# A change to a kernel

A Trainium2 kernel in Tile. Each change is traced through the code before it is run; then its result is given, and at the end why.

## The inputs

From the reference program:

~~~python
kernel_name = 'mk_adaln_d1_jaxref_r4_c5a041'
~~~

The reference program's inputs, by name, type and shape:

~~~text
L0_attn_x: float32 [16, 512, 256]
L0_attn_ln1_w: float32 [256]
L0_attn_ln1_b: float32 [256]
L0_attn_ln2_w: float32 [256]
L0_attn_ln2_b: float32 [256]
L0_attn_m1_W_in: float32 [1024, 256]
L0_attn_m1_conv_w: float32 [512, 4]
L0_attn_m1_conv_b: float32 [512]
L0_attn_m1_W_xp: float32 [144, 512]
L0_attn_m1_W_dt: float32 [512, 16]
L0_attn_m1_dt_b: float32 [512]
L0_attn_m1_A_log: float32 [512, 64]
L0_attn_m1_D: float32 [512]
L0_attn_m1_W_out: float32 [256, 512]
L0_attn_m2_W_in: float32 [1024, 256]
L0_attn_m2_conv_w: float32 [512, 4]
L0_attn_m2_conv_b: float32 [512]
L0_attn_m2_W_xp: float32 [144, 512]
L0_attn_m2_W_dt: float32 [512, 16]
L0_attn_m2_dt_b: float32 [512]
L0_attn_m2_A_log: float32 [512, 64]
L0_attn_m2_D: float32 [512]
L0_attn_m2_W_out: float32 [256, 512]
L0_ffn_w1_w: float32 [1024, 256]
L0_ffn_w1_s: float32 [1024]
L0_ffn_w2_w: float32 [1024, 256]
L0_ffn_w2_s: float32 [1024]
L0_ffn_h1_w: float32 [1024, 1024]
L0_ffn_h1_s: float32 [1024]
L0_ffn_h2_w: float32 [1024, 1024]
L0_ffn_h2_s: float32 [1024]
L0_ffn_w3_w: float32 [256, 1024]
L0_ffn_w3_s: float32 [256]
L0_c: float32 [16, 256]
L0_wmod: float32 [256, 1536]
~~~

## The kernel

This version passes the check below. Parts that the changes do not touch are left out, as marked.

~~~python
from contextlib import ExitStack
import concourse.bass as bass
import concourse.tile as tile
from concourse import mybir
from concourse._compat import with_exitstack
from concourse.masks import make_identity
F32 = mybir.dt.float32
F32R = mybir.dt.float32r
AF = mybir.ActivationFunctionType
ALU = mybir.AluOpType
PSUM = bass.MemoryType.PSUM
DRAM = bass.MemoryType.DRAM
EPS = 1e-5
LN_SET = "natural_log_exp_and_others"
LOG = []
ORDERED = (mybir.EngineType.PE, mybir.EngineType.Activation, mybir.EngineType.DVE, mybir.EngineType.Pool)
class _Timed:
    PRICE = {"V": (0.065, 1.04e-3), "S": (0.055, 0.833e-3), "G": (0.1, 2.2e-3)}
    def __init__(self, eng, name, clk):
        self.eng, self.name, self.clk = eng, name, clk
    def __getattr__(self, attr):
        fn = getattr(self.eng, attr)
        if self.name == "T":
            return fn
        def call(*args, **kw):
            if args and hasattr(args[0], "shape") and len(args[0].shape) > 1:
                n = 1
                for d in args[0].shape[1:]:
                    n *= d
                fix, per = self.PRICE[self.name]
                self.clk[self.name] += fix + per * n
            elif attr == "preload_act_table_set":
                self.clk[self.name] += 2.6
            return fn(*args, **kw)
        return call
def _check(tc, alog, ws, wr, flag):
    nc = tc.nc
    V, S, G, T = nc.vector, nc.scalar, nc.gpsimd, nc.tensor
    P = 128
    with tc.tile_pool(name="kp", bufs=1) as kp, tc.tile_pool(name="kw", bufs=3) as kw, \
            tc.tile_pool(name="kps", bufs=1, space=PSUM) as kps:
        n = len(ws)
        bad = kp.tile([P, n + 2], F32, name="kbad")
        ones = kp.tile([P, 1], F32, name="kones")
        G.memset(ones, 1.0)
        for s in range(2):
            al = kp.tile([P, 256], F32, name=f"kal{s}")
# ... lines 48 to 50 left out
        for i, w in enumerate(ws):
            t = kw.tile([P, 2048], F32, tag="kw", name=f"kw{i}")
# ... lines 53 to 56 left out
            h = kw.tile([P, 2048], F32R, tag="kh", name=f"kh{i}")
# ... lines 58 to 61 left out
        pb = kps.tile([1, n + 2], F32, name="kpb")
        T.matmul(pb, ones, bad, start=True, stop=True)
        r = kp.tile([1, n + 2], F32, name="kr")
        V.tensor_copy(r, pb)
        m = kp.tile([1, 1], F32, name="km")
# ... lines 67 to 69 left out
def adaln_mamba_kernel(tc, x, cT, wmod, lnw, w_in, convp, w_x, w_dt, alog, w_out,
                       f1, f2, fh1, fh2, f3, fs, s3, sel, bmask, half, out):
    nc = tc.nc
    with tc.tile_pool(name="fp", bufs=1) as fp, tc.tile_pool(name="wrp", bufs=1, space=DRAM) as wrp:
        flag = fp.tile([1, 1], mybir.dt.int32, name="flag")
        ws = [f1, f2, fh1[0:2], fh1[2:4], fh1[4:6], fh1[6:8], fh2[0:2], fh2[2:4], fh2[4:6], fh2[6:8], f3]
        wr = [wrp.tile([128, 2048], F32, name=f"wr{i}") for i in range(len(ws))]
# ... lines 77 to 85 left out
def _block(ctx, tc, wr, x, cT, wmod, lnw, w_in, convp, w_x, w_dt, alog, w_out,
# ... lines 87 to 89 left out
    V, S, G, T = (_Timed(e, n, clk) for e, n in ((nc.vector, "V"), (nc.scalar, "S"), (nc.gpsimd, "G"), (nc.tensor, "T")))
    dma = nc.sync.dma_start
    fast = wr is not None
    X = "f" if fast else "g"
    B, L, D = x.shape
    P = 128
    E, N = 512, 64
    NQ = 4
    NR = B // NQ
    CH = 32
    NCH = L // CH
    HALF = NCH // 2
    HID = 1024
    NM = HID // P
    WD = F32R if fast else F32
    NP = 2 if fast else 1
    ctx.enter_context(tc.manual_schedule(engines=set(ORDERED)))
    cp = ctx.enter_context(tc.tile_pool(name=X + "cp", bufs=1))
    p1 = ctx.enter_context(tc.tile_pool(name=X + "p1", bufs=1))
    p2 = ctx.enter_context(tc.tile_pool(name=X + "p2", bufs=2))
    p3 = ctx.enter_context(tc.tile_pool(name=X + "p3", bufs=3))
    ps1 = ctx.enter_context(tc.tile_pool(name=X + "ps1", bufs=1, space=PSUM))
    psw = ctx.enter_context(tc.tile_pool(name=X + "psw", bufs=1, space=PSUM))
    dr1 = ctx.enter_context(tc.tile_pool(name=X + "dr1", bufs=1, space=DRAM))
    dr4 = ctx.enter_context(tc.tile_pool(name=X + "dr4", bufs=4, space=DRAM))
    def wk(nm):
        return psw.tile([P, 512], F32, tag="wk", name=nm)
    ident = cp.tile([P, P], F32, name="ident")
    make_identity(nc, ident)
    S.preload_act_table_set(LN_SET)
    lnb = cp.tile([P, 4, D], F32, name="lnb")
    dma(lnb, lnw[None].broadcast_to([P, 4, D]))
    s3b = cp.tile([P, D], F32, name="s3b")
    dma(s3b, s3[None].broadcast_to([P, D]))
    fsb = cp.tile([P, 4, NM], F32, name="fsb")
    dma(fsb, fs)
    cvp, amat = [], []
    wdt = cp.tile([64, E], F32, name="wdt")
    for s in range(2):
        def ld(nm, src, shape):
            t_ = cp.tile(shape, F32, name=f"{nm}{s}")
            dma(t_, src)
            return t_
        dma(wdt[32 * s : 32 * s + 17], w_dt[s])
        cvp.append(ld("cvp", convp[s], [P, 6, 4]))
        na = 1 if fast else 256
        a_ = ld("amat", alog[s][:, 0:na], [P, na])
        S.activation(a_, a_, AF.Exp)
        V.tensor_scalar(a_, a_, -1.0, None, ALU.mult)
        amat.append(a_)
    hib = cp.tile([P, 2], F32, name="hib")
    dma(hib, half)
    selr = cp.tile([P, 4, 4, P], F32R, name="selr")
    for s in range(2):
        self_ = p2.tile([P, 2, 4, P], F32, tag="fw", name=f"self{s}")
        dma(self_, sel[:, 2 * s : 2 * s + 2])
        dst = selr[:, 2 * s : 2 * s + 2].rearrange("p a b c -> p (a b) c")
        src = self_.rearrange("p a b c -> p (a b) c")
        if fast:
            pa = wk(f"pa{s}")
            T.matmul(pa[:, 0:P], amat[s].broadcast_to([P, P]), ident, start=True, stop=True)
            ah = p2.tile([P, P], F32R, tag="sp", name=f"ah{s}")
            al = p1.tile([P, P], F32, tag="ll", name=f"al{s}")
            V.tensor_copy(ah, pa[:, 0:P])
            V.tensor_tensor(al, pa[:, 0:P], ah.bitcast(F32), ALU.subtract)
            V.tensor_scalar(al, al, hib[:, 1:2], None, ALU.mult)
            V.scalar_tensor_tensor(ah, ah.bitcast(F32), hib[:, 0:1], al, ALU.mult, ALU.add)
            V.tensor_tensor(dst, src, ah.bitcast(F32)[:, None, :].broadcast_to([P, 8, P]), ALU.mult)
        else:
            V.tensor_scalar(dst, src, hib[:, 0:1], None, ALU.mult)
    bm = cp.tile([P, 8, 2], F32, name="bm")
    dma(bm, bmask)
    dlo = cp.tile([64, P], F32, name="dlo")
    G.memset(dlo, 1.0)
    cst = []
    for s in range(2):
        row = []
        for i in range(2):
            t_ = cp.tile([P, NQ, 8, 32], F32, name=f"cst{s}{i}")
            G.memset(t_, 0.0)
            row.append(t_)
        cst.append(row)
    mod_d = dr1.tile([B, 6, D], F32, name="mod_d")
    ct = cp.tile([P, 2, B], F32, name="ct")
    dma(ct, cT)
    csl = cp.tile([P, 2, B], F32, name="csl")
    S.activation(csl, ct, AF.Silu)
    S.preload_act_table_set(LN_SET)
    for j in range(3):
        wm = p2.tile([P, 2, 512], F32, tag="fw", name=f"wm{j}")
        dma(wm, wmod[:, :, j * 512 : (j + 1) * 512])
        pm = wk(f"pm{j}")
        for k in range(2):
            T.matmul(pm[:B], csl[:, k, :], wm[:, k, :], start=(k == 0), stop=(k == 1))
        mo = p1.tile([B, 2, D], F32, tag="ysb", name=f"mo{j}")
        V.tensor_copy(mo, pm[:B].rearrange("p (a d) -> p a d", a=2))
        for a in range(2):
            i = 2 * j + a
            m = mo[:, a, :]
            if i in (1, 4):
                V.tensor_scalar(m, m, 1.0, None, ALU.add)
            if i in (2, 5):
                g1 = p1.tile([B, D], F32, tag="ll", name=f"g1_{i}")
                g2 = p1.tile([B, D], F32, tag="ee", name=f"g2_{i}")
                V.tensor_scalar(g1, m, 0.0, 2.0, ALU.is_ge, ALU.mult)
                V.tensor_scalar(g2, m, -1.0, None, ALU.mult)
                V.tensor_tensor(g2, m, g2, ALU.max)
                V.tensor_scalar(g2, g2, 0.25, None, ALU.max)
                V.tensor_scalar(g1, g1, -1.0, None, ALU.add)
                V.tensor_tensor(m, g1, g2, ALU.mult)
            dma(mod_d[:, i, :], m)
    mods = {}
    def mod_rows(r, a, b):
        if (r, a) not in mods:
            m = p1.tile([P, b - a, D], F32, tag=f"mod{a}", name=f"mod{r}_{a}")
            for q in range(NQ):
                dma(m[32 * q : 32 * q + 32], mod_d[NQ * r + q, a:b][None].broadcast_to([32, b - a, D]))
            mods[r, a] = m
        return mods[r, a]
    W, Q, BK, F, FD, AX, HV = "wait", "gpsimd", "bank", "fill", "filled", "table", "other table"
    xn_d, xm_d, xr_d = {}, {}, {}
    carry = {}
    ucur, dcur, bcur = {}, {}, {}
    ud_d, dd_d, bd_d, csb, gzs = {}, {}, {}, {}, {}
    ycm = {}
    ready = set()
    def g_norm(src, dst, nm):
        st = p1.tile([P, 2, 6], F32, tag="st" + nm[0], name=f"st{nm}")
        sm = p1.tile([P, 4, 2], F32, tag="sm" + nm[0], name=f"sm{nm}")
        mv = p1.tile([P, 2, 2], F32, tag="mv" + nm[0], name=f"mv{nm}")
        ve, nt, rs = sm[:, 0], sm[:, 1], sm[:, 2]
        for i in range(2):
            V.bn_stats(st[:, i], src[:, i])
        for i in range(2):
            V.bn_aggr(mv[:, i], st[:, i])
        V.tensor_scalar(ve, mv[:, :, 1], EPS, None, ALU.add)
        yield W, 1
        yield AX, 0
        S.activation(nt, ve, AF.Ln)
        S.activation(rs, nt, AF.Exp, scale=-0.5)
        yield W, 1
        V.tensor_tensor(nt, rs, rs, ALU.mult)
        V.tensor_tensor(nt, nt, ve, ALU.mult)
        V.tensor_scalar(nt, nt, -0.5, 1.5, ALU.mult, ALU.add)
        V.tensor_tensor(rs, rs, nt, ALU.mult)
        for i in range(2):
            V.tensor_scalar(dst[:, i], src[:, i], mv[:, i, 0:1], rs[:, i : i + 1], ALU.subtract, ALU.mult)
    def other_table(v, func):
        def part(a, b, back=False):
            S.activation(v[:, a:b], v[:, a:b], func)
            if back:
                S.preload_act_table_set(LN_SET)
        return [lambda: part(0, 512), lambda: part(512, 1536), lambda: part(1536, 2048, True)]
    def over2(row):
        return row[:, None, :].broadcast_to([P, 2, D])
    def tok_ap(buf, r, k):
        return buf[NQ * r : NQ * r + NQ, k * CH : (k + 1) * CH, :]
    def g_xn(r, c):
        h = p1.tile([P, 2, D], F32, tag="xta", name=f"xt{r}_{c}")
# ... lines 249 to 261 left out
        for i, k in enumerate(ks):
            d = dr1.tile([P, D], F32, tag=f"xnd{k}", name=f"xnd{r}_{k}", bufs=2)
            dma(d, h[:, i])
            xn_d[r, k] = d
    def g_prep(r, c):
        ks = (c, NCH - 1 - c)
        nm = f"{r}_{c}"
        while (r, ks[1]) not in xn_d:
            yield W, 1
        h = p1.tile([P, 2, D], F32, tag="xnp", name=f"xnl{nm}")
# ... lines 272 to 280 left out
        xT = p1.tile([P, 2, 2, P], F32, tag="xT", name=f"xT{nm}")
        S.activation(xT.rearrange("p s a b -> p (s a b)"), pt, AF.Copy)
        sil = p1.tile([P, 4, 4, P], F32, tag="sil", name=f"sil{nm}")
        def in_proj(s, hv):
            wi = p1.tile([P, 2, E], F32, tag="wi", name=f"wi{nm}_{s}{hv}")
            dma(wi, w_in[s][:, :, hv * E : (hv + 1) * E])
            yield W, 2
            yield BK, 0
            px = wk(f"px{nm}_{s}{hv}")
            for b in range(4):
                for kk in range(2):
                    T.matmul(px[:, b * P : (b + 1) * P], wi[:, kk, b * P : (b + 1) * P], xT[:, s, kk, :],
                             start=(kk == 0), stop=(kk == 1))
                    yield (F if b + kk < 4 else FD), 220
            return px
        for s in range(2):
            px = yield from in_proj(s, 0)
            xp = p1.tile([P, 4, NQ, CH + 3], F32, tag="xp", name=f"xp{nm}_{s}")
# ... lines 299 to 307 left out
            cr = p1.tile([P, 4, NQ, 3], F32, tag=f"cr{s}", name=f"cr{nm}_{s}")
# ... lines 309 to 312 left out
            ct_ = p1.tile([P, 4, NQ, CH], F32, tag="ee", name=f"ct{nm}_{s}")
# ... lines 314 to 327 left out
        def load_wx(s):
            wx = p1.tile([P, 4, 208], F32, tag="wi", name=f"wx{nm}_{s}")
            dma(wx, w_x[s])
            return wx
# ... lines 332 to 334 left out
        dts = {}
        def x_dbl(s, wx):
            xc = sil[:, s]
            yield BK, 0
            pd = wk(f"pd{nm}_{s}")
            for b in range(4):
                T.matmul(pd[0:16, P : 2 * P], wx[:, b, 192:208], xc[:, b, :], start=(b == 0), stop=(b == 3))
                yield F, 220
            for b in range(4):
                T.matmul(pd[:, 2 * P : 2 * P + N], xc[:, b, :], wx[:, b, 128:192], start=(b == 0), stop=(b == 3))
                if b == 1:
                    yield F, 220
            for b in range(4):
                T.matmul(pd[:, 0:P], wx[:, b, 0:128], xc[:, b, :], start=(b == 0), stop=(b == 3))
                yield (F if b < 3 else FD), 220
            S.activation(dlo[32 * s : 32 * s + 16, :], pd[0:16, P : 2 * P], AF.Copy)
            bh = p1.tile([P, 2, N], F32R, tag=f"bh{s}", name=f"bh{nm}_{s}")
            V.tensor_copy(bh[:, 0, :], pd[:, 2 * P : 2 * P + N])
            V.tensor_tensor(bh[:, 1, :], pd[:, 2 * P : 2 * P + N], bh[:, 0, :].bitcast(F32), ALU.subtract)
            cs = p3.tile([P, NQ, CH], F32, tag=f"cs{s}", name=f"cs{nm}_{s}")
            S.activation(cs.rearrange("p q t -> p (q t)"), pd[:, 0:P], AF.Copy)
            csb[s, c] = cs
            bd = dr4.tile([NQ, 2, CH, N], F32, tag=f"bd{s}", name=f"bd{nm}_{s}")
            for i in range(2):
                dma(bd[:, i], bh[:, i, :].bitcast(F32))
            bd_d[s, c] = bd
        def gates(s):
            gz = sil[:, 2 + s]
            gx = p1.tile([P, 4, P], F32, tag="gx", name=f"gx{nm}_{s}")
            G.tensor_tensor(gx, sil[:, s], gz, ALU.mult)
            G.tensor_tensor(gx, gx, cvp[s][:, 5, :, None].broadcast_to([P, 4, P]), ALU.mult)
            gd = dr4.tile([P, 2, 2, 4, NQ, 16], F32, tag=f"gd{s}", name=f"gd{nm}_{s}")
            for i, src in enumerate((gz, gx)):
                src = src.rearrange("p a (q t) -> p (a q) t", q=NQ)
                for hf in range(2):
                    dma(gd[:, hf, i].rearrange("p a q t -> p (a q) t"), src[:, :, 16 * hf : 16 * hf + 16])
            gzs[s, c] = gd
        def dt_in(s):
            yield BK, 0
            pdt = wk(f"pdt{nm}_{s}")
            for b in range(2):
                z = slice(256 * b, 256 * b + 256)
                T.matmul(pdt[:, z], dlo[32 * s : 32 * s + 17, :], wdt[32 * s : 32 * s + 17, z], start=True, stop=True)
                yield (F if b == 0 else FD), 430
            ee = p1.tile([P, E], F32, tag="ee", name=f"ee{nm}_{s}")
            dt = p1.tile([P, E], F32, tag=f"dt{s}", name=f"dt{nm}_{s}")
            S.activation(ee, pdt, AF.Abs)
            V.tensor_scalar(dt, pdt, 0.0, None, ALU.max)
            dts[s] = dt
            yield W, 1
            return ee
        def softplus(s, ee):
            dt = dts[s]
            yield AX, 0
            ll = p1.tile([P, E], F32, tag="ll", name=f"ll{nm}_{s}")
            S.activation(ee, ee, AF.Exp, scale=-1.0)
            S.activation(ll, ee, AF.Ln, bias=1.0)
            yield W, 1
            dd = p1.tile([P, E], F32, tag="gx", name=f"dd{nm}_{s}")
            V.tensor_scalar(dd, ee, 1.0, -1.0, ALU.add, ALU.add)
            yield W, 1
            G.tensor_tensor(ee, ee, dd, ALU.subtract)
            G.tensor_tensor(ll, ll, ee, ALU.add)
            G.tensor_tensor(dt, dt, ll, ALU.add)
        def split(src, store, n_, s):
            d = dr4.tile([NQ, 4, 2, 2, 8, 256], F32, tag=f"{n_}{s}", name=f"{n_}{nm}_{s}")
            hi = p2.tile([P, E], F32R, tag="sp", name=f"hi{n_}{nm}_{s}")
            lo = p2.tile([P, E], F32R, tag="sp", name=f"lo{n_}{nm}_{s}")
            V.tensor_copy(hi, src)
            yield W, 1
            G.tensor_tensor(lo, src, hi.bitcast(F32), ALU.subtract)
            for up, t_ in ((0, hi), (1, lo)):
                for hh in range(2):
                    dma(d[:, :, up, hh].rearrange("q o t e -> (q o) (t e)"), t_[:, hh * 256 : hh * 256 + 256].bitcast(F32))
            store[s, c] = d
        def u_mul(s):
            yield BK, 0
            pc = wk(f"pc{nm}_{s}")
            for b in range(4):
                T.transpose(pc[:, b * P : (b + 1) * P], sil[:, s, b, :], ident)
                if b == 1:
                    yield F, 220
            yield FD, 220
            uu = p1.tile([P, E], F32, tag="ll", name=f"uu{nm}_{s}")
            V.tensor_tensor(uu, pc, dts[s], ALU.mult)
            return uu
        yield from x_dbl(0, wx)
        wx = load_wx(1)
        ee = yield from dt_in(0)
        yield from softplus(0, ee)
        yield from x_dbl(1, wx)
        yield from split(dts[0], dd_d, "dd", 0)
        gates(0)
        uu = yield from u_mul(0)
        ee = yield from dt_in(1)
        yield from split(uu, ud_d, "ud", 0)
        yield W, 1
        yield from softplus(1, ee)
        gates(1)
        yield Q, 0
        yield from split(dts[1], dd_d, "dd", 1)
        uu = yield from u_mul(1)
        yield W, 2
        yield from split(uu, ud_d, "ud", 1)
        yield Q, 0
        yield W, 2
        ready.add((r, c))
    def g_oct(r, o):
        c, oo = divmod(o, 4)
        nm = f"{r}_{o}"
        u = p2.tile([P, 2, 2, 256], F32R, tag="U", name=f"U{nm}")
        d = p2.tile([P, 2, 2, 256], F32R, tag="Dr", name=f"D{nm}")
        bs = p1.tile([P, 2, 8, N], F32, tag="bs", name=f"bs{nm}")
        b = p2.tile([P, 2, 8, 2, N], F32R, tag="B", name=f"B{nm}")
        for s in range(2):
            ko = oo if s == 0 else 3 - oo
            for q in range(NQ):
                p0 = 32 * (2 * s + q // 2)
                dma(bs[p0 : p0 + 32, q % 2].rearrange("p a e -> p (a e)"),
                    bd_d[s, c][q, :, 8 * ko : 8 * ko + 8].rearrange("b t n -> b (t n)")[:, None].broadcast_to([2, 16, 8 * N]))
        for s in range(2):
            ko = oo if s == 0 else 3 - oo
            for q in range(NQ):
                p0 = 32 * (2 * s + q // 2)
                for t_, src in ((d, dd_d), (u, ud_d)):
                    blk = src[s, c][q, ko].rearrange("u h t e -> (u h t e)").rearrange("(p f) -> p f", p=16)
                    dma(t_[p0 : p0 + 32, q % 2].rearrange("p a e -> p (a e)").bitcast(F32),
                        blk[None].broadcast_to([2, 16, 512]))
        ucur[o], dcur[o], bcur[o] = u, d, b
        for s in range(2):
            ko = oo if s == 0 else 3 - oo
            k0 = 8 * ko
            par = ko % 2
            for hh in range(2):
                dst = cst[s][o % 2][64 * hh : 64 * hh + 64, :, :, :].rearrange("p q a b -> p q (a b)")
                st0 = 16 * par + hh
                dst = dst[:, :, st0 : st0 + 34 * 7 + 1 : 34]
                G.tensor_copy(dst, csb[s, c][64 * hh : 64 * hh + 64, :, k0 : k0 + 8])
        yield W, 4
        for q2 in range(2):
            G.tensor_tensor(b[:, q2], bs[:, q2][:, :, None, :].broadcast_to([P, 8, 2, N]),
                            bm[:, :, :, None].broadcast_to([P, 8, 2, N]), ALU.mult)
    def g_y(r, g, ysb):
        c, half = divmod(g, 2)
        ggs = []
        for s in range(2):
            k0 = 16 * half if s == 0 else 16 - 16 * half
            gg = p1.tile([P, 2, 4, NQ, 16], F32, tag=f"gg{s}", name=f"gg{r}_{g}_{s}")
            dma(gg, gzs[s, c][:, k0 // 16])
            ggs.append((k0, gg))
        yield W, 2
        yield BK, 0
        py = wk(f"py{r}_{g}")
# ... lines 488 to 491 left out
        for s, (k0, gg) in enumerate(ggs):
            if half == 0:
                ycm[s] = p1.tile([P, 4, NQ, CH], F32, tag=f"ycm{s}", name=f"ycm{r}_{g}_{s}")
# ... lines 495 to 506 left out
        nm = f"{r}_{c}"
        xm = p1.tile([P, 2, D], F32, tag="xm", name=f"xm{nm}")
# ... lines 509 to 513 left out
        for s in range(2):
            wo = p1.tile([P, 4, D], F32, tag="wo", name=f"wo{nm}_{s}")
# ... lines 516 to 527 left out
        if c < HALF:
            yield W, 1
            for s in range(2):
                d = dr1.tile([P, D], F32, tag=f"xmd{ks[s]}", name=f"xmd{nm}_{s}")
# ... lines 532 to 534 left out
        xn = p1.tile([P, 2, D], F32, tag="xny", name=f"xny{nm}")
# ... lines 536 to 542 left out
        xt = p1.tile([P, 2, D], F32, tag="xny", name=f"xty{nm}")
# ... lines 544 to 549 left out
        for s in range(2):
            d = dr1.tile([P, D], F32, tag=f"xrd{ks[s]}", name=f"xrd{nm}_{s}", bufs=2)
# ... lines 552 to 554 left out
    def g_ffn(r, ks):
        nm = f"{r}_{ks[0]}"
        m = mod_rows(r, 3, 6)
        xr = p1.tile([P, 2, D], F32, tag="xr", name=f"xr{nm}")
# ... lines 559 to 561 left out
        h = p1.tile([P, 2, D], F32, tag="hf", name=f"hf{nm}")
# ... lines 563 to 572 left out
        hT = p1.tile([P, NP, 2, 256], WD, tag="hT", name=f"hT{nm}")
# ... lines 574 to 580 left out
        def w_blk(li, wsrc, mm):
            if not fast:
                return wsrc[mm]
            i, n = ((0, 256), (1, 256), (2 + mm // 2, 1024), (6 + mm // 2, 1024))[li]
            m_ = mm if li < 2 else mm % 2
            return wr[i][:, n * m_ : n * m_ + n].rearrange("p (k c) -> p k c", c=P)
        def load_w(wsrc, nk, li, mm):
            w = p2.tile([P, nk, P], WD, tag="fw", name=f"fw{nm}_{li}_{mm}")
            dma(w.bitcast(F32) if fast else w, w_blk(li, wsrc, mm))
            return w
        def layer(src, wsrc, nk, li, o, mul):
            w = load_w(wsrc, nk, li, 0)
            for mm in range(NM):
# ... lines 594 to 614 left out
        def parts(o, li):
# ... lines 616 to 618 left out
            hl = p1.tile([P, 2, NM, 256], F32R, tag="ahl", name=f"hl{nm}_{li}")
# ... lines 620 to 629 left out
        o = ap_.tile([P, NM, 256], F32, tag="act", name=f"act{nm}_0")
# ... lines 631 to 637 left out
        src = yield from parts(o, 1)
        for li, wsrc in ((2, fh1), (3, fh2)):
            o = ap_.tile([P, NM, 256], F32, tag="act", name=f"act{nm}_{li}")
# ... lines 641 to 647 left out
        for hv in range(2):
            w = p2.tile([P, 4, D], WD, tag="fw", name=f"fw3{nm}_{hv}")
            dma(w.bitcast(F32) if fast else w,
                wr[10][:, 1024 * hv : 1024 * hv + 1024].rearrange("p (k c) -> p k c", c=D) if fast else f3[:, 4 * hv : 4 * hv + 4, :])
            w3.append(w)
        yield W, 2
        yield BK, 0
        pf = wk(f"p3{nm}")
        for i in range(2):
            cost = 0
            for kk in range(NM):
                for h_ in range(NP):
                    T.matmul(pf[:, i * D : i * D + D], src[:, h_, kk, i * P : (i + 1) * P], w3[kk // 4][:, kk % 4, :],
                             start=(kk == 0 and h_ == 0), stop=(kk == NM - 1 and h_ == NP - 1))
                    cost += 110 if fast else 430
                if cost >= 220 and not (i == 1 and kk == NM - 1):
                    yield F, cost
                    cost = 0
        yield FD, cost
        ot = p1.tile([P, 2, D], F32, tag="hf", name=f"ot{nm}")
        V.tensor_tensor(ot, pf.rearrange("p (i d) -> p i d", i=2), over2(s3b), ALU.mult)
        yield W, 1
        G.tensor_tensor(ot, ot, over2(m[:, 2, :]), ALU.mult)
        G.tensor_tensor(ot, ot, xr, ALU.add)
        yield Q, 0
        for i, k in enumerate(ks):
            dma(tok_ap(out, r, k), ot[:, i])
    Hs = [[ps1.tile([P, 512], F32, name=f"H{s}{i}") for i in range(2)] for s in range(2)]
    dtps = [ps1.tile([P, 2, 256], F32, name=f"dtps{i}") for i in range(2)]
    yps = ps1.tile([P, 2, 256], F32, name="yps")
    dbg = []
    queues = {"oct": [], "y": [], "xn": [], "prep": [], "ffn": []}
    state = {q: [W, 0] for q in queues}
    cur = {"own": None, "full": False, "credit": 0, "now": 0, "time": 0.0, "other": None}
    SLOT = 1.95 if fast else 2.6
    LEAD = 4 if fast else 2
    def step(qn):
        dbg.append(f" {qn}:{queues[qn][0].gi_frame.f_lineno if queues[qn][0].gi_frame else 0}")
        try:
            st, val = next(queues[qn][0])
        except StopIteration:
            queues[qn].pop(0)
            st, val = W, 0
        if st in (F, FD):
            cur["own"], cur["full"] = qn, st == FD
            state[qn] = [st, 0]
            return val
        if cur["own"] == qn:
            cur["own"], cur["full"] = None, False
        if st == Q:
            val = 1 + max(0, int((clk["G"] - cur["time"]) / SLOT + 0.7))
            st = W
        state[qn] = [st, val if st == HV else cur["now"] + val]
        return 0
    def pump_light():
        if cur["full"]:
            step(cur["own"])
        for qn in queues:
            while queues[qn] and ((state[qn][0] == W and state[qn][1] <= cur["now"])
                                  or (state[qn][0] == AX and cur["other"] is None)):
                step(qn)
    def pump_fill(budget, start=True):
        cur["credit"] = min(cur["credit"] + budget, budget)
        while cur["credit"] > 0 and not cur["full"]:
            qn = cur["own"]
            if qn is None and start:
                qn = next((n for n in queues if queues[n] and state[n][0] == BK), None)
                if qn == "ffn" and queues["prep"] and state["prep"][0] == W and state["prep"][1] <= cur["now"] + 1:
                    return
            if qn is None:
                return
            cur["credit"] -= step(qn)
    def other_step():
        qn = cur["other"]
        state[qn][1].pop(0)()
        if not state[qn][1]:
            state[qn] = [W, cur["now"] + 1]
            cur["other"] = None
    def finish_other():
        while cur["other"] is not None:
            other_step()
    def drain(names, chunk=None):
        while (any(queues[n] for n in names) or cur["own"]) and (chunk is None or chunk not in ready):
            finish_other()
            if cur["own"]:
                step(cur["own"])
            for qn in names:
                if queues[qn] and cur["own"] is None:
                    if state[qn][0] == HV:
                        cur["other"] = qn
                        finish_other()
                    step(qn)
    dA = {}
    def row(s, t):
        o, j = divmod(t, 8)
        return o, (j if s == 0 else 7 - j)
    def dt_fill(s, t, half):
        o, tk = row(s, t)
        T.matmul(dtps[half], selr[:, 2 * s + half, tk // 2, :], dcur[o][:, :, tk % 2, :], start=True, stop=True)
    def dt_exp(s, t):
        dA[s, t] = [p3.tile([P, 2, 256], F32, tag=f"dA{i}", name=f"dA{i}_{s}_{t}", bufs=LEAD + 1) for i in range(2)]
        for i, d in enumerate(dA[s, t]):
            if fast:
                S.activation(d, dtps[i], AF.Exp)
            else:
                V.tensor_tensor(d, dtps[i], amat[s][:, None, :].broadcast_to([P, 2, 256]), ALU.mult)
                S.activation(d, d, AF.Exp)
    def y_step(r, s, t, hs):
        o, tk = row(s, t)
        cw = cst[s][o % 2]
        for q in range(NQ):
            T.matmul(yps[32 * q : 32 * q + 32, s, :], cw[:, q, tk, :], hs[q // 2][:, (q % 2) * 256 : (q % 2) * 256 + 256],
                     start=(t % 16 == 0 and s == 0), stop=(t % 16 == 15), skip_group_check=True)
        if s == 1 and t % 16 == 15:
            ysb = p1.tile([P, 2, 256], F32, tag="ysb", name=f"ysb{r}_{t}")
            S.activation(ysb.rearrange("p a b -> p (a b)"), yps.rearrange("p a b -> p (a b)"), AF.Copy)
            queues["y"].append(g_y(r, t // 16, ysb))
    def nxt(r, c, n):
        c += n
        return (r, c) if c < NCH else (r + 1, c - NCH)
    queues["xn"] += [g_xn(0, 0), g_xn(0, 1)]
    queues["prep"].append(g_prep(0, 0))
    for r in range(NR):
        BG = 900 if not fast else 680
        pend = []
        late = []
        drain(["xn", "prep"], (r, 0))
        queues["oct"].append(g_oct(r, 0))
        drain(["oct"])
        for i in range(2):
            dt_fill(0, 1, i)
        done = 1
        for t in range(L):
            o, j = divmod(t, 8)
            c = t // CH
            if t % CH == 0:
                n1, n2 = nxt(r, c, 1), nxt(r, c, 2)
                if r == 0 and c == 0:
                    queues["prep"].append(g_prep(*n1))
                if n2[0] < NR:
                    if n2[1] < HALF:
                        queues["xn"].append(g_xn(*n2))
                    queues["prep"].append(g_prep(*n2))
            if j == 1 and o + 1 < L // 8:
                c1 = (o + 1) // 4
                drain(["xn", "prep"], (r, c1))
                queues["oct"].append(g_oct(r, o + 1))
            for s in range(2):
                cur["now"] += 1
                cur["time"] = max(cur["time"] + 1.87, max(clk.values()) - 1.5)
                for e_ in clk:
                    clk[e_] = max(clk[e_], cur["time"])
                o, tk = row(s, t)
                u, b = ucur[o], bcur[o]
                H = Hs[s]
                if t > 0:
                    if (s, t) not in dA: print("MISS", 2*t+s, done, cur, {q: v[0] for q, v in state.items()}, dbg)
                    for i, da in enumerate(dA.pop((s, t))):
                        V.tensor_tensor(H[i], H[i], da.rearrange("p q e -> p (q e)"), ALU.mult)
                k = 2 * t + s
                if cur["other"] is None and done >= k + LEAD - 1:
                    cur["other"] = next((n for n in queues if queues[n] and state[n][0] == HV), None)
                fills = []
                if not fast:
                    finish_other()
                if cur["other"] is not None:
                    other_step()
                else:
                    for n in range(2):
                        if done + 1 < 2 * L and done < k + LEAD and (n == 0 or clk["S"] < clk["V"] + 0.5):
                            for f in fills:
                                dt_fill(*f)
                            done += 1
                            dt_exp(done % 2, done // 2)
                            fills = [((done + 1) % 2, (done + 1) // 2, i) for i in range(2)] if done + 1 < 2 * L else []
                if len(pend) == 2:
                    y_step(r, *pend.pop(0))
                pump_fill(BG // 2, False)
                for i in range(2):
                    if fills:
                        dt_fill(*fills[i])
                    for q in (2 * i, 2 * i + 1):
                        p0 = 32 * (2 * s + i)
                        i_ = T.matmul(H[i][:, (q % 2) * 256 : (q % 2) * 256 + 256],
                                 b[p0 : p0 + 32, q % 2, tk].rearrange("p h n -> p (h n)"),
                                 u[p0 : p0 + 32, q % 2, tk % 2, :],
                                 start=(t == 0 and q % 2 == 0), stop=True, skip_group_check=True)
                LOG.append((getattr(i_, "name", None) or i_.ins.name, r, t, s, "".join(dbg))); dbg.clear()
                for l_ in late:
                    nc.vector.tensor_copy(*l_)
                late = []
                pump_light()
                hs = [p3.tile([P, 512], F32, tag=f"hs{i}", name=f"hs{i}_{r}_{t}_{s}") for i in range(2)]
                for i in range(2):
                    if clk["S"] <= clk["V"] or (i == 0 and clk["S"] < clk["V"] + 0.8):
                        S.activation(hs[i], H[i], AF.Copy)
                    else:
                        clk["V"] += 0.6
                        late.append((hs[i], H[i]))
                pump_fill(BG // 2)
                pend.append((s, t, hs))
        for l_ in late:
            V.tensor_copy(*l_)
        for p_ in pend:
            y_step(r, *p_)
    drain(list(queues))
def _layout(i):
    import numpy as np
    f = np.float32
    c = np.ascontiguousarray
    P = 128
    a = {}
# ... lines 860 to 862 left out
    a["wmod"] = c(i["L0_wmod"].reshape(2, P, -1).transpose(1, 0, 2))
    a["lnw"] = c(np.stack([i["L0_attn_ln1_w"], i["L0_attn_ln1_b"], i["L0_attn_ln2_w"], i["L0_attn_ln2_b"]]))
    def both(fn):
        return c(np.stack([fn(lambda n, m=m: i[f"L0_attn_{m}_{n}"]) for m in ("m1", "m2")]))
    a["w_in"] = both(lambda g: g("W_in").T.reshape(2, P, 1024).transpose(1, 0, 2))
    a["convp"] = both(lambda g: np.concatenate([g("conv_w").T, g("conv_b")[None], g("D")[None]]).reshape(6, 4, P).transpose(2, 0, 1))
    xp = lambda w: w.T.reshape(4, P, -1).transpose(1, 0, 2)
    a["w_x"] = both(lambda g: xp(np.concatenate([g("W_xp")[80:144]] * 2 + [g("W_xp")[16:80], g("W_xp")[0:16]])))
    a["w_dt"] = both(lambda g: np.concatenate([g("W_dt").T, g("dt_b")[None]]))
    a["alog"] = both(lambda g: g("A_log").reshape(2, 256, 64).transpose(0, 2, 1).reshape(P, 256))
    a["w_out"] = both(lambda g: g("W_out").T.reshape(4, P, 256).transpose(1, 0, 2))
# ... lines 874 to 878 left out
    a["f3"] = c(i["L0_ffn_w3_w"].T.reshape(8, P, 256).transpose(1, 0, 2))
    a["fs"] = c(np.stack([i[f"L0_ffn_{n}_s"].reshape(8, P) for n in ("w1", "w2", "h1", "h2")]).transpose(2, 0, 1))
    a["s3"] = i["L0_ffn_w3_s"]
    qd, p = np.arange(P) // 32, np.arange(P) % 32
    bp, h, t4 = p // 16, (p // 4) % 2, p % 4
    col = np.arange(P) // 64
    a["sel"] = ((qd[:, None, None, None] == np.arange(4)[None, :, None, None])
                & (t4[:, None, None, None] == np.arange(4)[None, None, :, None])
                & (h[:, None, None, None] == col[None, None, None, :])).astype(f)
    a["half"] = np.stack([bp == 0, bp == 1], 1).astype(f)
    a["bmask"] = ((t4[:, None, None] == (np.arange(8) // 2)[None, :, None])
                  & (h[:, None, None] == np.arange(2)[None, None, :])).astype(f)
    return a
_INS = ["x", "cT", "wmod", "lnw", "w_in", "convp", "w_x", "w_dt", "alog", "w_out",
        "f1", "f2", "fh1", "fh2", "f3", "fs", "s3", "sel", "bmask", "half"]
def kernel(**inputs):
    import numpy as _np
    import concourse.bacc as _bacc
    import concourse.tile as _tile
    from concourse import mybir as _mybir
    from concourse.bass_utils import run_bass_kernel_spmd as _run
    laid = _layout({k: _np.asarray(v) for k, v in inputs.items()})
    nc = _bacc.Bacc("TRN2", target_bir_lowering=False, num_devices=1)
    arrays, args = {}, []
    for name in _INS:
        a = _np.ascontiguousarray(laid[name])
        arrays[f"in_{name}_dram"] = a
        args.append(nc.dram_tensor(f"in_{name}_dram", a.shape, _mybir.dt.from_np(a.dtype), kind="ExternalInput").ap())
    args.append(nc.dram_tensor("out_0_dram", laid["x"].shape, F32, kind="ExternalOutput").ap())
# ... lines 908 to 912 left out
~~~

## The check

Each version is built for the chip and then run in the instruction-level simulator with its race detector on. The run must end, and the outputs must be finite and agree with the reference within bounds. A version can fail by a data race, a semaphore race, a deadlock, NaN or inf, wrong values, a read of memory that it has not written, or a refusal by the build. The simulator fills memory that was never written with NaN and refuses most reads of bytes that still belong to an earlier tile. Tile gives a tile its slot at its first write; tiles of one tag take their slots in the order in which the code first writes them, while other ready work may be reordered; a deadlock over slots is found when the kernel is built.

## Change 1, to the kernel above

~~~diff
--- before.py
+++ after.py
@@ -109,7 +109,7 @@
     p2 = ctx.enter_context(tc.tile_pool(name=X + "p2", bufs=2))
     p3 = ctx.enter_context(tc.tile_pool(name=X + "p3", bufs=3))
     ps1 = ctx.enter_context(tc.tile_pool(name=X + "ps1", bufs=1, space=PSUM))
-    psw = ctx.enter_context(tc.tile_pool(name=X + "psw", bufs=1, space=PSUM))
+    psw = ctx.enter_context(tc.tile_pool(name=X + "psw", bufs=2, space=PSUM))
     dr1 = ctx.enter_context(tc.tile_pool(name=X + "dr1", bufs=1, space=DRAM))
     dr4 = ctx.enter_context(tc.tile_pool(name=X + "dr4", bufs=4, space=DRAM))
     def wk(nm):
@@ -139,24 +139,23 @@
         amat.append(a_)
     hib = cp.tile([P, 2], F32, name="hib")
     dma(hib, half)
-    selr = cp.tile([P, 4, 4, P], F32R, name="selr")
-    for s in range(2):
-        self_ = p2.tile([P, 2, 4, P], F32, tag="fw", name=f"self{s}")
-        dma(self_, sel[:, 2 * s : 2 * s + 2])
-        dst = selr[:, 2 * s : 2 * s + 2].rearrange("p a b c -> p (a b) c")
-        src = self_.rearrange("p a b c -> p (a b) c")
-        if fast:
-            pa = wk(f"pa{s}")
-            T.matmul(pa[:, 0:P], amat[s].broadcast_to([P, P]), ident, start=True, stop=True)
-            ah = p2.tile([P, P], F32R, tag="sp", name=f"ah{s}")
-            al = p1.tile([P, P], F32, tag="ll", name=f"al{s}")
-            V.tensor_copy(ah, pa[:, 0:P])
-            V.tensor_tensor(al, pa[:, 0:P], ah.bitcast(F32), ALU.subtract)
-            V.tensor_scalar(al, al, hib[:, 1:2], None, ALU.mult)
-            V.scalar_tensor_tensor(ah, ah.bitcast(F32), hib[:, 0:1], al, ALU.mult, ALU.add)
-            V.tensor_tensor(dst, src, ah.bitcast(F32)[:, None, :].broadcast_to([P, 8, P]), ALU.mult)
-        else:
-            V.tensor_scalar(dst, src, hib[:, 0:1], None, ALU.mult)
+    selr = cp.tile([P, 2, 4, P], F32R, name="selr")
+    self_ = p1.tile([P, 2, 4, P], F32, tag="wi", name="self")
+    dma(self_, sel)
+    dst = selr.rearrange("p a b c -> p (a b) c")
+    src = self_.rearrange("p a b c -> p (a b) c")
+    if fast:
+        pa = wk("pa")
+        T.matmul(pa[:, 0:P], amat[1].broadcast_to([P, P]), ident, start=True, stop=True)
+        ah = p2.tile([P, P], F32R, tag="sp", name="ah")
+        al = p1.tile([P, P], F32, tag="ll", name="al")
+        V.tensor_copy(ah, pa[:, 0:P])
+        V.tensor_tensor(al, pa[:, 0:P], ah.bitcast(F32), ALU.subtract)
+        V.tensor_scalar(al, al, hib[:, 1:2], None, ALU.mult)
+        V.scalar_tensor_tensor(ah, ah.bitcast(F32), hib[:, 0:1], al, ALU.mult, ALU.add)
+        V.tensor_tensor(dst, src, ah.bitcast(F32)[:, None, :].broadcast_to([P, 8, P]), ALU.mult)
+    else:
+        V.tensor_scalar(dst, src, hib[:, 0:1], None, ALU.mult)
     bm = cp.tile([P, 8, 2], F32, name="bm")
     dma(bm, bmask)
     dlo = cp.tile([64, P], F32, name="dlo")
@@ -210,7 +209,7 @@
     xn_d, xm_d, xr_d = {}, {}, {}
     carry = {}
     ucur, dcur, bcur = {}, {}, {}
-    ud_d, dd_d, bd_d, csb, gzs = {}, {}, {}, {}, {}
+    dt0_d, ud_d, dd_d, bd_d, csb, gzs = {}, {}, {}, {}, {}, {}
     ycm = {}
     ready = set()
     def g_norm(src, dst, nm):
@@ -423,7 +422,12 @@
         ee = yield from dt_in(0)
         yield from softplus(0, ee)
         yield from x_dbl(1, wx)
-        yield from split(dts[0], dd_d, "dd", 0)
+        yield Q, 0
+        d = dr4.tile([CH, 2, NQ, 256], F32, tag="dt0", name=f"dt0{nm}")
+        for hh in range(2):
+            for q in range(NQ):
+                dma(d[:, hh, q], dts[0][CH * q : CH * q + CH, 256 * hh : 256 * hh + 256])
+        dt0_d[c] = d
         gates(0)
         uu = yield from u_mul(0)
         ee = yield from dt_in(1)
@@ -456,7 +460,7 @@
             ko = oo if s == 0 else 3 - oo
             for q in range(NQ):
                 p0 = 32 * (2 * s + q // 2)
-                for t_, src in ((d, dd_d), (u, ud_d)):
+                for t_, src in ((d, dd_d), (u, ud_d))[1 - s :]:
                     blk = src[s, c][q, ko].rearrange("u h t e -> (u h t e)").rearrange("(p f) -> p f", p=16)
                     dma(t_[p0 : p0 + 32, q % 2].rearrange("p a e -> p (a e)").bitcast(F32),
                         blk[None].broadcast_to([2, 16, 512]))
@@ -673,14 +677,15 @@
         for i, k in enumerate(ks):
             dma(tok_ap(out, r, k), ot[:, i])
     Hs = [[ps1.tile([P, 512], F32, name=f"H{s}{i}") for i in range(2)] for s in range(2)]
-    dtps = [ps1.tile([P, 2, 256], F32, name=f"dtps{i}") for i in range(2)]
+    dtps = ps1.tile([P, 2, 256], F32, name="dtps")
     yps = ps1.tile([P, 2, 256], F32, name="yps")
     dbg = []
     queues = {"oct": [], "y": [], "xn": [], "prep": [], "ffn": []}
     state = {q: [W, 0] for q in queues}
-    cur = {"own": None, "full": False, "credit": 0, "now": 0, "time": 0.0, "other": None}
+    cur = {"own": None, "full": [], "credit": 0, "now": 0, "time": 0.0, "other": None}
     SLOT = 1.95 if fast else 2.6
     LEAD = 4 if fast else 2
+    AHEAD = 2
     def step(qn):
         dbg.append(f" {qn}:{queues[qn][0].gi_frame.f_lineno if queues[qn][0].gi_frame else 0}")
         try:
@@ -689,31 +694,29 @@
             queues[qn].pop(0)
             st, val = W, 0
         if st in (F, FD):
-            cur["own"], cur["full"] = qn, st == FD
+            cur["own"] = qn if st == F else None
+            if st == FD:
+                cur["full"].append(qn)
             state[qn] = [st, 0]
             return val
-        if cur["own"] == qn:
-            cur["own"], cur["full"] = None, False
         if st == Q:
             val = 1 + max(0, int((clk["G"] - cur["time"]) / SLOT + 0.7))
             st = W
         state[qn] = [st, val if st == HV else cur["now"] + val]
         return 0
+    def evacuate():
+        while cur["full"]:
+            step(cur["full"].pop(0))
     def pump_light():
-        if cur["full"]:
-            step(cur["own"])
+        evacuate()
         for qn in queues:
             while queues[qn] and ((state[qn][0] == W and state[qn][1] <= cur["now"])
                                   or (state[qn][0] == AX and cur["other"] is None)):
                 step(qn)
-    def pump_fill(budget, start=True):
+    def pump_fill(budget):
         cur["credit"] = min(cur["credit"] + budget, budget)
-        while cur["credit"] > 0 and not cur["full"]:
-            qn = cur["own"]
-            if qn is None and start:
-                qn = next((n for n in queues if queues[n] and state[n][0] == BK), None)
-                if qn == "ffn" and queues["prep"] and state["prep"][0] == W and state["prep"][1] <= cur["now"] + 1:
-                    return
+        while cur["credit"] > 0 and len(cur["full"]) < 2:
+            qn = cur["own"] or next((n for n in queues if queues[n] and state[n][0] == BK), None)
             if qn is None:
                 return
             cur["credit"] -= step(qn)
@@ -727,31 +730,51 @@
         while cur["other"] is not None:
             other_step()
     def drain(names, chunk=None):
-        while (any(queues[n] for n in names) or cur["own"]) and (chunk is None or chunk not in ready):
-            finish_other()
-            if cur["own"]:
-                step(cur["own"])
+        finish_other()
+        evacuate()
+        while cur["own"]:
+            step(cur["own"])
+            evacuate()
+        while any(queues[n] for n in names) and (chunk is None or chunk not in ready):
             for qn in names:
-                if queues[qn] and cur["own"] is None:
+                if queues[qn]:
                     if state[qn][0] == HV:
                         cur["other"] = qn
                         finish_other()
                     step(qn)
-    dA = {}
+                    while state[qn][0] == F:
+                        step(qn)
+                    evacuate()
+    dA, dA0 = {}, {}
     def row(s, t):
         o, j = divmod(t, 8)
         return o, (j if s == 0 else 7 - j)
-    def dt_fill(s, t, half):
-        o, tk = row(s, t)
-        T.matmul(dtps[half], selr[:, 2 * s + half, tk // 2, :], dcur[o][:, :, tk % 2, :], start=True, stop=True)
-    def dt_exp(s, t):
-        dA[s, t] = [p3.tile([P, 2, 256], F32, tag=f"dA{i}", name=f"dA{i}_{s}_{t}", bufs=LEAD + 1) for i in range(2)]
-        for i, d in enumerate(dA[s, t]):
-            if fast:
-                S.activation(d, dtps[i], AF.Exp)
-            else:
-                V.tensor_tensor(d, dtps[i], amat[s][:, None, :].broadcast_to([P, 2, 256]), ALU.mult)
-                S.activation(d, d, AF.Exp)
+    def dt_load(t):
+        c, k = divmod(t, CH)
+        d = p3.tile([P, NQ, 256], F32, tag="dA0", name=f"dA0_{t}", bufs=(LEAD + AHEAD) // 2 + 1)
+        for hh in range(2):
+            dma(d[64 * hh : 64 * hh + 64].rearrange("p q e -> p (q e)"),
+                dt0_d[c][k, hh].rearrange("q e -> (q e)")[None].broadcast_to([64, NQ * 256]))
+        dA[0, t] = [d[:, 0:2], d[:, 2:4]]
+        dA0[t] = d
+    def dt_fill(t, half):
+        o, tk = row(1, t)
+        T.matmul(dtps, selr[:, half, tk // 2, :], dcur[o][:, :, tk % 2, :], start=True, stop=True)
+    def dt_exp0(t):
+        d = dA0.pop(t)
+        if fast:
+            S.activation(d, d, AF.Exp, scale=amat[0][:, 0:1])
+        else:
+            V.tensor_tensor(d, d, amat[0][:, None, :].broadcast_to([P, NQ, 256]), ALU.mult)
+            S.activation(d, d, AF.Exp)
+    def dt_exp1(t, half):
+        d = p3.tile([P, 2, 256], F32, tag=f"dA1{half}", name=f"dA1{half}_{t}", bufs=LEAD // 2 + 1)
+        dA.setdefault((1, t), []).append(d)
+        if fast:
+            S.activation(d, dtps, AF.Exp)
+        else:
+            V.tensor_tensor(d, dtps, amat[1][:, None, :].broadcast_to([P, 2, 256]), ALU.mult)
+            S.activation(d, d, AF.Exp)
     def y_step(r, s, t, hs):
         o, tk = row(s, t)
         cw = cst[s][o % 2]
@@ -774,9 +797,11 @@
         drain(["xn", "prep"], (r, 0))
         queues["oct"].append(g_oct(r, 0))
         drain(["oct"])
-        for i in range(2):
-            dt_fill(0, 1, i)
-        done = 1
+        for t in range(1, 1 + (LEAD + AHEAD) // 2):
+            dt_load(t)
+        loaded = (LEAD + AHEAD) // 2
+        dt_fill(1, 0)
+        done, half0 = 1, None
         for t in range(L):
             o, j = divmod(t, 8)
             c = t // CH
@@ -807,25 +832,34 @@
                 k = 2 * t + s
                 if cur["other"] is None and done >= k + LEAD - 1:
                     cur["other"] = next((n for n in queues if queues[n] and state[n][0] == HV), None)
-                fills = []
                 if not fast:
                     finish_other()
+                half1 = None
                 if cur["other"] is not None:
                     other_step()
                 else:
                     for n in range(2):
                         if done + 1 < 2 * L and done < k + LEAD and (n == 0 or clk["S"] < clk["V"] + 0.5):
-                            for f in fills:
-                                dt_fill(*f)
+                            if done % 2 == 0 and half1 is not None:
+                                break
                             done += 1
-                            dt_exp(done % 2, done // 2)
-                            fills = [((done + 1) % 2, (done + 1) // 2, i) for i in range(2)] if done + 1 < 2 * L else []
+                            if done % 2 == 0:
+                                dt_exp0(done // 2)
+                            else:
+                                half1 = done // 2
+                                dt_exp1(half1, 0)
+                while loaded + 1 < L and 2 * (loaded + 1) <= k + LEAD + AHEAD and (loaded + 1) // CH in dt0_d:
+                    loaded += 1
+                    dt_load(loaded)
                 if len(pend) == 2:
                     y_step(r, *pend.pop(0))
-                pump_fill(BG // 2, False)
+                pump_fill(BG // 2)
+                if half0 is not None:
+                    dt_fill(half0, 0)
+                    half0 = None
+                if half1 is not None:
+                    dt_fill(half1, 1)
                 for i in range(2):
-                    if fills:
-                        dt_fill(*fills[i])
                     for q in (2 * i, 2 * i + 1):
                         p0 = 32 * (2 * s + i)
                         i_ = T.matmul(H[i][:, (q % 2) * 256 : (q % 2) * 256 + 256],
@@ -844,6 +878,10 @@
                     else:
                         clk["V"] += 0.6
                         late.append((hs[i], H[i]))
+                if half1 is not None:
+                    dt_exp1(half1, 1)
+                    if half1 + 1 < L:
+                        half0 = half1 + 1
                 pump_fill(BG // 2)
                 pend.append((s, t, hs))
         for l_ in late:
@@ -882,7 +920,7 @@
     qd, p = np.arange(P) // 32, np.arange(P) % 32
     bp, h, t4 = p // 16, (p // 4) % 2, p % 4
     col = np.arange(P) // 64
-    a["sel"] = ((qd[:, None, None, None] == np.arange(4)[None, :, None, None])
+    a["sel"] = ((qd[:, None, None, None] == np.arange(2, 4)[None, :, None, None])
                 & (t4[:, None, None, None] == np.arange(4)[None, None, :, None])
                 & (h[:, None, None, None] == col[None, None, None, :])).astype(f)
     a["half"] = np.stack([bp == 0, bp == 1], 1).astype(f)
~~~

### Trace

1. Hunks in order.
 - `psw` bufs 1 to 2: tag "wk" gets two PSUM banks.
 - `selr` shrinks to [P,2,4,P], `self_` moves to tag "wi", and `pa`, `ah`, `al` are built once from `amat[1]`.
 - `dt0_d` is added. In g_prep, `split(dts[0], ...)` becomes eight DMAs into DRAM tag "dt0".
 - g_oct: the loop tuple is sliced by `[1 - s :]`.
 - `dtps` becomes one bank. `cur["full"]` becomes a list, `evacuate` is new, and pump_fill and drain are rewritten.
 - New `dt_load`, `dt_exp0`, `dt_exp1`, `dA0`; tags "dA0", "dA10", "dA11".
 - Main loop: `loaded`, `half0`, `half1`, `AHEAD`.
 - `_layout`: `sel` keeps only quadrants 2 and 3.

2. PSUM space. `Hs` takes 4 banks, `dtps` 1 (2x256 fp32 = 2 KiB), `yps` 1, "wk" 2, which makes 8. The former sum was 4+2+1+1 = 8. The Trainium skill's PSUM page gives 8 banks of 2 KiB per partition, so it fits.

3. SBUF space. In the fast block "dA0" is 4 x 4 KiB, "dA1x" is 2 x 3 x 2 KiB, together 28 KiB against 2 x 5 x 2 = 20 KiB before. `selr` gives back 4 KiB, so growth is 4 KiB. `self_` is 4 KiB, equal to `wi` at 2x512 fp32. The total cannot be formed because tiles are left out.

4. Does the DRAM route for s=0 carry the right values? The store is `dma(d[:, hh, q], dts[0][CH * q : CH * q + CH, 256 * hh : ...])`: token k of row q, channel half hh. The load puts `dt0_d[c][k, hh]` on partitions 64hh to 64hh+63 with columns (q, e). `H[i]` holds q = 2i, 2i+1 in its columns, and `dA[0, t] = [d[:, 0:2], d[:, 2:4]]` matches. `alog` is laid out on partition 64h+n, and `scale=amat[0][:, 0:1]` is a legal per-partition pointer operand. The layout is right.

5. Is `dt0_d[c]`, which lacks r, stale in a later r? Time 32(c+1) is loaded once 2(32c+32) <= k+6, thus k >= 64c+58, t >= 32c+29. `drain(["xn", "prep"], (r, c1))` at t = 32c+25 has already run prep for that chunk, which assigns `dt0_d[c]` long before `ready.add`. The first loads of each r follow `drain(["xn", "prep"], (r, 0))`. The key has been renewed each time.

6. Slots of "dA0" in the fast block: 1, 2, 3 are loaded before the loop. Load 4 needs 8 <= k+6, k = 2, which is after the multiply of (0,1) at the head of k = 2. Four slots cover 1 to 4. For "dA1x", time t is written at k >= 2t-3 and t-2 was consumed at k = 2t-3, so three slots suffice. No cycle appears.

7. Banks under pump_fill: at most one open ("own") plus fulls below 2, and a full one is stepped by `evacuate` in pump_light. In the printed generators each `yield FD` is followed by the evacuating reads before another `yield BK`. g_ffn and g_y are partly left out, so nothing is claimed for their hidden lines.

8. Who writes the tile `d` of g_oct, tag "Dr"? The loop reads `for t_, src in ((d, dd_d), (u, ud_d))[1 - s :]`.
 - s = 0: slice [1:], which leaves only (u, ud_d). Partitions 0 to 63 (`p0` = 0, 0, 32, 32) of `d` get no DMA.
 - s = 1: slice [0:], both pairs. `p0` = 64, 64, 96, 96, so partitions 64 to 127 of `d` are written.
 
 g_oct is printed in full. Its remaining writes go to `bs`, `b` and `cst`, and no memset touches `d`. The tile is [P,2,2,256] F32R, made afresh for each octet. After all DMAs, half of it is unwritten.

9. Who reads it? `T.matmul(dtps, selr[:, half, tk // 2, :], dcur[o][:, :, tk % 2, :], start=True, stop=True)`. Both operands take all 128 partitions, so K = 128 and the moving operand includes partitions 0 to 63 of `d`. The question is whether the zeros in `sel` excuse this: `qd == np.arange(2, 4)` makes the stationary rows 0 to 63 zero (`hib` and `ah` keep them finite). That zero is multiplied, not skipped. Per the Trainium skill's tensor engine page, each cell multiplies its stored weight by the incoming value and adds it to the sum across K. The operand bytes are still read, and 0 x NaN is NaN. Before the change the same full-height read was safe because s = 0 filled rows 0 to 63.

10. When is it met first? `dt_fill(1, 0)` runs directly after `drain(["oct"])`, before the time loop. `row(1, 1)` gives o = 0, tk = 6, so it reads `dcur[0][:, :, 0, :]` with rows 0 to 63 unwritten. This does not depend on scheduling, and the non-fast block makes the same call. The bytes are either never written (NaN fill) or left from an earlier tile, for example of `_check`'s pools, which the simulator refuses.

11. Second place: the order of `half0` and `dt_exp1` in the fast block. Suppose step k takes half1 = 1 and then exp0(2), ending with done = 4 and `half0 = 2`. At the next step n = 0 has done = 4, even, with `half1` None, so `dt_exp1(2, 0)` is issued. `dt_fill(half0, 0)` comes only later in that step, after pump_fill. The exp reads `dtps` still holding half 1 of t = 1. Tile orders the accesses as written, so the values are wrong but not racing. It needs two exps in one step after an even `done`, which `clk["S"] < clk["V"] + 0.5` permits: one half costs 0.055 + 512 x 0.833e-3 = 0.48. In the non-fast block LEAD = 2 holds it to one per step. This fault depends on the cost clock and comes after the one in steps 8 to 10.

12. The other new operands: broadcast DMA sources from DRAM are legal, and `dA.setdefault((1, t), [])` gets both halves before the multiply of (1, t). No further fault found there.

13. Weighing: the forecast is a read of partitions 0 to 63 of the "Dr" tile by the first `dt_fill`, certain on every schedule and ahead of the stale `dtps` values of step 11. NaN in `dtps`, and from there in `dA` and `H`, would be the same cause seen later. The version is expected to fail as an unwritten read.

Verdict before the run: it reads memory that it has not written, or goes out of bounds (chance of passing: 3 in 100).

### Result

The version read memory that it had not written, or went out of bounds.

~~~text
RuntimeError: Attempt to read data for sbuf tensor D0_0_654 (id: 120) accessed memory that's partially uninitialized
~~~

## Trying a fix

Steps 8 to 10 found this: D0_0 is `d` of `g_oct(0, 0)`, whose partitions 0 to 63 the first `dt_fill` reads. Slicing both operands to 64:128 keeps every nonzero `sel` row. The hidden fault of step 11 is mended too, by filling before `dt_exp1`.

~~~diff
--- before.py
+++ after.py
@@ -760,5 +760,5 @@
     def dt_fill(t, half):
         o, tk = row(1, t)
-        T.matmul(dtps, selr[:, half, tk // 2, :], dcur[o][:, :, tk % 2, :], start=True, stop=True)
+        T.matmul(dtps, selr[64:128, half, tk // 2, :], dcur[o][64:128, :, tk % 2, :], start=True, stop=True)
     def dt_exp0(t):
         d = dA0.pop(t)
@@ -848,4 +848,7 @@
                             else:
                                 half1 = done // 2
+                                if half0 is not None:
+                                    dt_fill(half0, 0)
+                                    half0 = None
                                 dt_exp1(half1, 0)
                 while loaded + 1 < L and 2 * (loaded + 1) <= k + LEAD + AHEAD and (loaded + 1) // CH in dt0_d:
~~~

The matmul now contracts only the 64 partitions that the s = 1 DMAs write, and the dropped stationary rows were zero. A pending `half0` always equals the next `half1`, so its fill now precedes the exp that reads it. No space is added. The risks are the K = 64 operands at partition 64 and an ordering fault among the partly hidden generators now that two "wk" banks can be full. Both look small. Chance of passing: 83 in 100.

The patched version passed the check.

The run confirms that the reported read is gone and the outputs agree; the patched version was not run on a chip. The slice cures the fault and keeps all of the change; a memset of `d[0:64].bitcast(F32)` in `g_oct` would be another place. No run tested the `half0` hunk alone, so the fault of step 11 is not proven. Where it acts, that hunk gives up having `y_step` and the first `pump_fill` ahead of the fill.

## Why change 1 failed

The deciding rule is the checker's, shown by the message: a matmul reads every partition that its operands name, whatever the weights. The Trainium skill's tensor engine page, where each cell multiplies its stored weight by the incoming value, shows no skipping. Before the change, the s = 0 DMAs from `dd_d` filled the lower rows of `d`, so a full-height operand was safe.

On a chip (not run), finite leftovers times zero would add nothing, while leftover NaN or infinity bits would be expected to spoil `dtps`. The harm depends on what was left there.

The trace in hindsight. The forecast was right, by the right cause. Steps 8 to 10 decided it: the slice, the full-height read, and the first `dt_fill`. Step 10 is loose where it says that `dt_fill(1, 0)` runs directly after `drain(["oct"])`: the loop of `dt_load(t)` stands between them, but it writes a tile `d` of its own, with tag "dA0", and not the `d` of `g_oct`. The failing run settles that zero weights do not excuse unwritten rows.

Step 11 is false where it says "It needs two exps in one step after an even `done`". Starting at done = 3 with `half0 = 2`, `dt_exp0(2)` and then `dt_exp1(2, 0)` can also run in one step, before `dt_fill(half0, 0)`.

The patched version closes that order by filling a pending `half0` before `dt_exp1`. Its pass does not show whether the clocks ever chose the bad order before, or whether the fast block ran. Step 7 left hidden lines of `g_ffn` and `g_y` unclaimed, and step 3 formed no total.

To carry over. When a change stops filling some partitions of a matmul operand, check whether the matmul still spans them. Zero stationary rows do not remove the read, so the rows need a writer or the operand must be narrowed.
